# A change to a kernel

A Trainium2 kernel in raw Bass. Each change is traced through the code before it is run; then its result is given, and at the end why.

## The inputs

From the reference program:

~~~python
kernel_name = 'mk_seq_preln_d1_jaxref_r8_45be99'
~~~

The reference program's inputs, by name, type and shape:

~~~text
L0_attn_x: float32 [4, 512, 256]
L0_attn_Wq: float32 [256, 2048]
L0_attn_Wk: float32 [256, 512]
L0_attn_Wv: float32 [256, 512]
L0_attn_Wo: float32 [2048, 256]
L0_attn_gq: float32 [128]
L0_attn_gk: float32 [128]
L0_ffn_w_router: float32 [8, 256]
L0_ffn_wg: float32 [8, 640, 256]
L0_ffn_wu: float32 [8, 640, 256]
L0_ffn_wd: float32 [8, 256, 640]
L0_ffn_sg: float32 [2, 640, 256]
L0_ffn_su: float32 [2, 640, 256]
L0_ffn_sd: float32 [2, 256, 640]
~~~

## The kernel

This version passes the check below. Parts that the changes do not touch are left out, as marked.

~~~python
import concourse.bass as bass
from concourse import mybir
from contextlib import ExitStack
from math import sqrt
F32 = mybir.dt.float32
F32R = mybir.dt.float32r
ALU = mybir.AluOpType
ACT = mybir.ActivationFunctionType
AX = mybir.AxisListType
P = 128
BATCH, SEQ, HID = 4, 512, 256
HEADS, KV, D = 16, 4, 128
GROUP = HEADS // KV
QT = SEQ // P
KT = HID // P
TILES = BATCH * QT
GW = GROUP * D
STEPS = QT * KV
LAG = 2
RAW = 6
# ... lines 21 to 36 stand in the diff
        def sb(name, shape, dt=F32):
            return ctx.enter_context(nc.sbuf_tensor(name, shape, dt))
        def bank(name):
            return ctx.enter_context(nc.psum_tensor(name, [P, 512], F32))
        def sem(name):
            return ctx.enter_context(nc.semaphore(name))
        def f32(ap):
            return ap.bitcast(F32)
        KV_COLS, ALL_COLS = 2 * KV * D, (2 * KV + HEADS) * D
        w_hi, w_lo = sb("w_hi", [P, KT, ALL_COLS], F32R), sb("w_lo", [P, KT, ALL_COLS], F32R)
        wo_hi, wo_lo = sb("wo_hi", [P, HEADS, HID], F32R), sb("wo_lo", [P, HEADS, HID], F32R)
        kT_hi, kT_lo = sb("kT_hi", [P, KV, SEQ], F32R), sb("kT_lo", [P, KV, SEQ], F32R)
        v_hi, v_lo = sb("v_hi", [P, QT, KV * D], F32R), sb("v_lo", [P, QT, KV * D], F32R)
        x_tok = sb("x_tok", [P, QT, HID])
        xn = sb("xn", [P, HID])
        xnT_hi, xnT_lo = sb("xnT_hi", [P, 2, HID], F32R), sb("xnT_lo", [P, 2, HID], F32R)
        k_tok, kn = sb("k_tok", [P, KV * D]), sb("kn", [P, KV * D])
        q_tok = sb("q_tok", [P, 2, GW])
# ... lines 55 to 67 stand in the diff
        rq, rstd = sb("rq", [P, KV + 1, GROUP]), sb("rstd", [P, 2])
        rowmax, nbias = sb("rowmax", [P, STEPS, GROUP]), sb("nbias", [P, STEPS, GROUP])
        rowsum, rinv = sb("rowsum", [P, STEPS, GROUP]), sb("rinv", [P, STEPS, GROUP])
        raw = probs[:, :, :, :].rearrange("p a h s -> p (a h s)").rearrange("p (r c) -> p r c", r=RAW)
        shared = [bank("shared0"), bank("shared1")]
        scores = [bank("scores0"), bank("scores1"), bank("scores2")]
        flip = [bank("flip0"), bank("flip1")]
        mixed = bank("mixed")
        s_const, s_zero = sem("s_const"), sem("s_zero")
# ... lines 77 to 83 stand in the diff
        s_xnT, s_kT, s_v, s_qT = sem("s_xnT"), sem("s_kT"), sem("s_v"), sem("s_qT")
        s_sq, s_ssq, s_rms_eps, s_rms = sem("s_sq"), sem("s_ssq"), sem("s_rms_eps"), sem("s_rms")
        s_kn = sem("s_kn")
        s_scores, s_max, s_nbias, s_exp, s_rinv, s_probs = (
            sem("s_scores"), sem("s_max"), sem("s_nbias"), sem("s_exp"), sem("s_rinv"), sem("s_probs"))
        s_flip, s_pT_hi, s_pT = sem("s_flip"), sem("s_pT_hi"), sem("s_pT")
# ... lines 90 to 99 stand in the diff
                return w_hi[:, k, c:c + 1024], w_lo[:, k, c:c + 1024]
            h = (n - 6) * 4
            return (wo_hi[:, h:h + 4, :].rearrange("p h n -> p (h n)"),
                    wo_lo[:, h:h + 4, :].rearrange("p h n -> p (h n)"))
        @block.sync
        def _(sp):
            for free in s_stored:
                sp.sem_inc(free, 32)
            for i in range(QT):
                sp.dma_start(x_tok[:, i, :], x[i * P:(i + 1) * P, :]).then_inc(s_x[i], 16)
# ... lines 110 to 148 left out
        def _(pool):
# ... lines 150 to 160 left out
            pool.affine_select(out=diagonal, in_=diagonal, compare_op=ALU.is_ge, fill=NEG,
                               base=0, pattern=[[-1, P]], channel_multiplier=1).then_inc(s_const, 1)
            def layernorm_scale(n):
                pool.wait_ge(s_eps, n)
                pool.tensor_tensor(rstd[:, 0:1], mv_eps[:, 0:1], power[:, 0:1], ALU.pow).then_inc(s_rstd, 1)
            def rms_scale(slot, n):
                pool.wait_ge(s_rms_eps, n)
                pool.tensor_tensor(rq[:, slot, :], ssq_eps[:, :], power[:, :], ALU.pow).then_inc(s_rms, 1)
            layernorm_scale(1)
# ... lines 170 to 219 stand in the diff
                elif kind == "V":
                    nc.scalar.activation(v_hi[:, i, :], src[:, :], ACT.Copy).then_inc(s_hi, 1)
                elif kind == "QT":
                    nc.scalar.activation(qT_hi[:, g % 2, :], src[:, :], ACT.Copy).then_inc(s_hi, 1)
                elif kind == "KT":
# ... lines 225 to 296 stand in the diff
            def split_weights(n):
                dve.wait_ge(s_w_hi, n + 1)
                high, lo_ = piece_parts(n)
                low(lo_, raw[:, n % RAW, :], high, s_w_lo)
            def layernorm_stats(src, n):
                nc.vector.bn_stats(stats[:, :], src).then_inc(s_bn, 1)
                dve.wait_ge(s_bn, n)
                hold()
                nc.vector.bn_aggr(mv[:, 0:2], stats[:, :]).then_inc(s_var, 1)
                dve.wait_ge(s_var, n)
                nc.vector.tensor_scalar(mv_eps[:, 0:1], mv[:, 1:2], 1e-5, None, ALU.add).then_inc(s_eps, 1)
            def layernorm_apply(out_, src, n, sem_):
                dve.wait_ge(s_rstd, n)
                nc.vector.tensor_scalar(out_, src, mv[:, 0:1], rstd[:, 0:1],
                                        ALU.subtract, ALU.mult).then_inc(sem_, 1)
            def sum_squares(slot, parity, n):
                dve.wait_ge(s_sq, n)
                nc.vector.tensor_reduce(ssq[:, slot, :],
# ... lines 315 to 325 stand in the diff
                                        k_tok[:, :].rearrange("p (g d) -> p g d", d=D),
                                        rq[:, KV, :].unsqueeze(2).to_broadcast([P, KV, D]),
                                        ALU.mult).then_inc(s_kn, 1)
            def fill(kind, i, g, n, parity, hi):
                src = shared[parity]
                if kind in ("K", "Q"):
                    dve.wait_ge(s_fill, n + 1)
                    tok = k_tok[:, :] if kind == "K" else q_tok[:, g % 2, :]
                    nc.vector.tensor_copy(tok, src[:, :]).then_inc(s_drain, 1)
                    return
                dve.wait_ge(s_hi, hi)
                if kind == "XT":
                    low(xnT_lo[:, i % 2, :], src[:, 0:HID], xnT_hi[:, i % 2, :], s_drain)
                elif kind == "V":
                    low(v_lo[:, i, :], src[:, :], v_hi[:, i, :], s_drain)
                elif kind == "QT":
                    low(qT_lo[:, g % 2, :], src[:, :], qT_hi[:, g % 2, :], s_drain)
                elif kind == "KT":
                    s = i % QT * P
                    nc.vector.scalar_tensor_tensor(
# ... lines 346 to 352 stand in the diff
            nc.vector.scalar_tensor_tensor(out=gscale[:, :], in0=gains[:, 0:1], scalar=1.0 / sqrt(D),
                                           in1=gains[:, 1:2], op0=ALU.mult, op1=ALU.mult).then_inc(s_gscale, 1)
            dve.wait_ge(s_gscale, 1)
            dve.wait_ge(s_x[0], 16)
            layernorm_stats(x_tok[:, 0, :], 1)
            dve.wait_ge(s_const, 8)
# ... lines 359 to 471 stand in the diff
                nc.tensor.matmul(out_, a_lo, b_hi, start=first, stop=False)
                nc.tensor.matmul(out_, a_hi, b_lo, start=False, stop=False)
                return nc.tensor.matmul(out_, a_hi, b_hi, start=False, stop=last)
            def project(out_, parity, c):
                for k in range(KT):
                    last = product(out_, xnT_hi[:, parity, k * P:(k + 1) * P], xnT_lo[:, parity, k * P:(k + 1) * P],
                                   w_hi[:, k, c:c + 512], w_lo[:, k, c:c + 512], k == 0, k == KT - 1)
                return last
            def turn(out_, src, tiles):
# ... lines 481 to 493 stand in the diff
                elif kind == "Q":
                    last = project(to, i % 2, KV_COLS + g * GW)
                elif kind == "KT":
                    pe.wait_ge(s_kn, tile)
                    last = turn(to, kn, KV)
# ... lines 499 to 588 stand in the diff
ROWS = BT * P
PAIRS = [(0, 2), (2, 2), (4, 1)]
PAIR_AT = [0, 2 * KT * 2 * P, 2 * KT * 4 * P]
DOWN_AT = 2 * KT * INNER
WCOLS = DOWN_AT + IT * HID
LAST_AT = WCOLS - HID
PIECE_AT = PAIR_AT + [DOWN_AT, LAST_AT, WCOLS]
PIECES_E = len(PIECE_AT) - 1
META = EXPERTS + 1
WIDE = HID + META
SHARED, SHARED_BLOCKS = 2, BATCH * SEQ // ROWS
TOP = 2
BLOCKS = TOP * BATCH * SEQ // ROWS + EXPERTS - 1
# ... lines 602 to 610 left out
    for first, count in PAIRS:
        cols = slice(first * P, (first + count) * P)
# ... lines 613 to 615 left out
def build_experts(nc, packed, wr, out, x2_dram, x2n_dram, slots_dram):
    ctx = ExitStack()
    with ctx:
        def sb(name, shape, dt=F32):
            return ctx.enter_context(nc.sbuf_tensor(name, shape, dt))
        def bank(name):
            return ctx.enter_context(nc.psum_tensor(name, [P, 512], F32))
        def sem(name):
            return ctx.enter_context(nc.semaphore(name))
        def f32(ap):
            return ap.bitcast(F32)
# ... lines 627 to 637 left out
        before, ones = sb("before", [P, P]), sb("ones", [P, P])
        wr_sb = sb("wr_sb", [P, KT, EXPERTS])
        wr_hi, wr_lo = sb("wr_hi", [P, KT, EXPERTS], F32R), sb("wr_lo", [P, KT, EXPERTS], F32R)
        TE = [P, TILES, EXPERTS]
        score, first_of, second_of = sb("score", TE), sb("first_of", TE), sb("second_of", TE)
        tmp, count, place = sb("tmp", TE), sb("count", TE), sb("place", TE)
# ... lines 644 to 647 left out
        slot_f, slot = sb("slot_f", [P, TOP, TILES]), sb("slot", [P, TOP, TILES], mybir.dt.int32)
# ... lines 649 to 680 left out
        s_w_hi, s_w = sem("e_w_hi"), sem("e_w")
# ... lines 682 to 685 left out
        s_y, s_res, s_stored = sem("e_y"), sem("e_res"), sem("e_stored")
# ... lines 687 to 894 left out
            def step(ins):
                steps[0] += 1
                ins.then_inc(s_rt, 1)
                dve.wait_ge(s_rt, steps[0])
            def low(out_, src, hi, s):
                nc.vector.tensor_tensor(out_, src, f32(hi), ALU.subtract).then_inc(s, 1)
# ... lines 901 to 1087 left out
            def product(out_, a_hi, a_lo, b_hi, b_lo, first, last):
                nc.tensor.matmul(out_, a_lo, b_hi, start=first, stop=False)
                nc.tensor.matmul(out_, a_hi, b_lo, start=False, stop=False)
                return nc.tensor.matmul(out_, a_hi, b_hi, start=False, stop=last)
# ... lines 1092 to 1220 left out
    def scratch(name, rows, columns=HID):
# ... lines 1222 to 1231 left out
    x2, x2n, slots = scratch("x2_dram", tokens), scratch("x2n_dram", tokens), scratch("slots_dram", BLOCKS * ROWS, WIDE)
# ... lines 1233 to 1236 left out
~~~

## The check

Each version is built for the chip and then run in the instruction-level simulator with its race detector on. The run must end, and the outputs must be finite and agree with the reference within bounds. A version can fail by a data race, a semaphore race, a deadlock, NaN or inf, wrong values, a read of memory that it has not written, or a refusal by the build. The simulator fills memory that was never written with NaN and refuses most reads of bytes that still belong to an earlier tile.

## Change 1, to the kernel above

~~~diff
--- before.py
+++ after.py
@@ -21,16 +21,46 @@
 NEG = -1.0e30
 def lookahead(i, g):
     if g == 0:
-        return [("V", i, 0), ("Q", i, 2), ("QT", i, 1)]
+        return ([("V", i, 0)] if i else []) + [("Q", i, 2), ("QT", i, 1)]
     if g == 1:
         return [("XT", i + 1, 0), ("Q", i, 3), ("QT", i, 2)]
     if g == 2:
-        first = [("WO", i - 1, 0)] if i else []
-        return first + [("K", i + 1, 0), ("Q", i + 1, 0), ("QT", i, 3)]
+        return [("WO", i - 1, 0)] + ([] if i else [("V", i, 0)]) + [("K", i + 1, 0), ("Q", i + 1, 0), ("QT", i, 3)]
     return [("KT", i + 1, 0), ("Q", i + 1, 1), ("QT", i + 1, 0)]
 FIRST_FILLS = [("XT", 0, 0), ("K", 0, 0), ("Q", 0, 0), ("KT", 0, 0), ("Q", 0, 1), ("QT", 0, 0)]
-FILLS = 1 + sum(len(lookahead(i, g)) for i in range(QT) for g in range(KV))
-PT_FILLS = KV * QT * (QT + 1) // 2
+NFIRST = len(FIRST_FILLS)
+HIGH_FILLS = ("XT", "V", "QT", "KT")
+def fills_before(u, kinds=("XT", "V", "QT", "KT", "K", "Q", "WO")):
+    return sum(kind in kinds for v in range(u) for kind, _, _ in lookahead(v // KV, v % KV))
+def flips_before(u):
+    return sum(v // KV + 1 for v in range(u))
+FILLS, HIGHS, SQUARES, FLIPS = fills_before(STEPS), fills_before(STEPS, HIGH_FILLS), fills_before(STEPS, ("K", "Q")), flips_before(STEPS)
+NORMS = 2 * QT
+assert FILLS % 2 == 0 and FLIPS % 2 == 0
+HIGHS0, SQUARES0, NORMS0 = 3, 3, 1
+PEEL = KV
+def count(batch, per_batch, within):
+    reg, after = batch
+    return reg * per_batch + after * per_batch + within
+def before_step(batch, u, back):
+    reg, after = batch
+    if u >= back:
+        return batch, u - back
+    if isinstance(reg, int) and reg + after == 0:
+        return None
+    return (reg, after - 1), u - back + STEPS
+def all_steps(engine, step):
+    for u in range(PEEL):
+        step((0, 0), u)
+    with engine.Fori(0, BATCH - 1) as b:
+        for u in range(PEEL, STEPS):
+            step((b, 0), u)
+        for u in range(PEEL):
+            step((b, 1), u)
+    for u in range(PEEL, STEPS):
+        step((0, BATCH - 1), u)
+def norms_before(u):
+    return (u + 1) // 2
 def build_attention(nc, x, wq, wk, wv, wo, gq, gk, x_next, x2_dram, x2n_dram, slots_dram, out):
     ctx = ExitStack()
     with ctx:
@@ -55,13 +85,15 @@
         squares = sb("squares", [P, 2, GW])
         qT_hi, qT_lo = sb("qT_hi", [P, 2, GW], F32R), sb("qT_lo", [P, 2, GW], F32R)
         probs = sb("probs", [P, LAG + 1, GROUP, SEQ])
+        probs_first = sb("probs_first", [P, GROUP, P])
         pT_hi, pT_lo = sb("pT_hi", [P, QT, GW], F32R), sb("pT_lo", [P, QT, GW], F32R)
         oT_hi, oT_lo = sb("oT_hi", [P, HEADS * P], F32R), sb("oT_lo", [P, HEADS * P], F32R)
-        x2, x2n = sb("x2", [P, 2, HID]), sb("x2n", [P, 2, HID])
+        rows_out = sb("rows_out", [P, 4 * HID])
+        x2, x2n = (rows_out[:, c:c + 2 * HID].rearrange("p (t n) -> p t n", n=HID) for c in (0, 2 * HID))
         ident, mask = sb("ident", [P, P]), sb("mask", [P, SEQ])
         power = sb("power", [P, GROUP])
         gains, gscale = sb("gains", [P, 2]), sb("gscale", [P, 1])
-        empty = sb("empty", [P, BT, WIDE])
+        empty = rows_out[:, 0:BT * WIDE].rearrange("p (a n) -> p a n", a=BT)
         junk = sb("junk", [P, 96])
         stats, mv, mv_eps = sb("stats", [P, 6]), sb("mv", [P, 4]), sb("mv_eps", [P, 2])
         ssq, ssq_eps = sb("ssq", [P, KV + 1, GROUP]), sb("ssq_eps", [P, GROUP])
@@ -77,7 +109,7 @@
         s_x = [sem(f"s_x{i}") for i in range(QT)]
         s_raw = [sem(f"s_raw{i}") for i in range(RAW)]
         s_gain, s_gscale = sem("s_gain"), sem("s_gscale")
-        s_w_hi, s_w_lo = sem("s_w_hi"), sem("s_w_lo")
+        s_w_hi, s_w_lo, s_wo_lo = sem("s_w_hi"), sem("s_w_lo"), sem("s_wo_lo")
         s_bn, s_var, s_eps, s_rstd, s_xn = sem("s_bn"), sem("s_var"), sem("s_eps"), sem("s_rstd"), sem("s_xn")
         s_fill, s_drain = sem("s_fill"), sem("s_drain")
         s_hi = sem("s_hi")
@@ -90,10 +122,11 @@
         s_mixed, s_oT_hi, s_oT = sem("s_mixed"), sem("s_oT_hi"), sem("s_oT")
         s_x2n, s_stored = sem("s_x2n"), [sem("s_stored0"), sem("s_stored1")]
         CREDIT = 4
-        NFIRST = len(FIRST_FILLS)
-        STAT = 5 * QT
+        def probs_of(u, h):
+            n_keys = (u // KV + 1) * P
+            return probs[:, (u - 1) % (LAG + 1), h, 0:n_keys] if u else probs_first[:, h, :]
         block = ctx.enter_context(nc.Block())
-        PIECES = 10
+        PIECES, POOL_PIECES = 10, 6
         def piece_parts(n):
             if n < 6:
                 k, c = n % 2, n // 2 * 1024
@@ -170,50 +203,37 @@
             rms_scale(KV, 1)
             rms_scale(0, 2)
             rms_scale(1, 3)
+            for n in range(POOL_PIECES, PIECES):
+                pool.wait_ge(s_w_hi, n + 1)
+                high, lo_ = piece_parts(n)
+                pool.tensor_tensor(lo_, raw[:, n % RAW, :], f32(high), ALU.subtract).then_inc(s_wo_lo, 1)
             with pool.Fori(0, BATCH) as b:
-                ln, st = 1, 3
                 def small_scales(u):
-                    nonlocal ln, st
                     i, g = u // KV, u % KV
-                    if g == 0 or (g == 2 and i > 0):
-                        ln += 1
-                        layernorm_scale(b * 2 * QT + ln)
+                    squares_now = b * SQUARES + SQUARES0 + fills_before(u, ("K", "Q"))
+                    if g % 2 == 0:
+                        layernorm_scale(b * NORMS + NORMS0 + norms_before(u) + 1)
                     if g == 2:
-                        st += 1
-                        rms_scale(KV, b * STAT + st)
-                    st += 1
-                    rms_scale((g + 2) % KV, b * STAT + st)
-                for i in range(QT):
-                    for g in range(KV):
-                        u = i * KV + g
-                        n_keys = (i + 1) * P
-                        if u:
-                            small_scales(u - 1)
-                        for h in range(GROUP):
-                            if h % 2 == 0:
-                                pool.wait_ge(s_rinv, b * 2 * STEPS + 2 * u + h // 2 + 1)
-                            row = probs[:, u % (LAG + 1), h, 0:n_keys]
-                            scale = rinv[:, u, h:h + 1].to_broadcast([P, n_keys])
-                            pool.tensor_tensor(row, row, scale, ALU.mult).then_inc(s_probs, 1)
+                        rms_scale(KV, squares_now + 1)
+                    rms_scale((g + 2) % KV, squares_now + 1 + (g == 2))
+                for u in range(STEPS):
+                    if u:
+                        small_scales(u - 1)
+                    for h in range(GROUP):
+                        if h % 2 == 0:
+                            pool.wait_ge(s_rinv, b * 2 * STEPS + 2 * u + h // 2 + 1)
+                        row = probs_of(u, h)
+                        scale = rinv[:, u, h:h + 1].to_broadcast([P, (u // KV + 1) * P])
+                        pool.tensor_tensor(row, row, scale, ALU.mult).then_inc(s_probs, 1)
                 small_scales(STEPS - 1)
-                ln += 1
-                layernorm_scale(b * 2 * QT + ln)
+            layernorm_scale(BATCH * NORMS + NORMS0 + 1)
         @block.scalar
         def _(act):
             def split_weights(n):
                 act.wait_ge(s_raw[n % RAW], 32 * (n // RAW + 1))
                 nc.scalar.activation(piece_parts(n)[0], raw[:, n % RAW, :], ACT.Copy).then_inc(s_w_hi, 1)
-            def fill(kind, i, g, n, sq):
-                src = shared[n_of[0] % 2]
-                if kind in ("K", "Q"):
-                    tok = k_tok[:, :] if kind == "K" else q_tok[:, g % 2, :]
-                    act.wait_ge(s_drain, n + 1)
-                    if sq is not None:
-                        act.wait_ge(s_ssq, sq - 1)
-                    nc.scalar.activation(squares[:, n_of[1] % 2, :], tok, ACT.Square).then_inc(s_sq, 1)
-                    return
-                if kind == "WO":
-                    return
+            def fill(kind, i, g, n, parity):
+                src = shared[parity]
                 act.wait_ge(s_fill, n + 1)
                 if kind == "XT":
                     nc.scalar.activation(xnT_hi[:, i % 2, :], src[:, 0:HID], ACT.Copy).then_inc(s_hi, 1)
@@ -225,72 +245,78 @@
                     s = i % QT * P
                     nc.scalar.activation(kT_hi[:, :, s:s + P], src[:, :].rearrange("p (g k) -> p g k", g=KV),
                                          ACT.Copy, scale=gscale[:, 0:1]).then_inc(s_hi, 1)
-            n_of = [0, 0]
+            def square(kind, g, n, squared, parity):
+                tok = k_tok[:, :] if kind == "K" else q_tok[:, g % 2, :]
+                act.wait_ge(s_drain, n + 1)
+                if not isinstance(squared, int) or squared >= 2:
+                    act.wait_ge(s_ssq, squared - 1)
+                nc.scalar.activation(squares[:, parity, :], tok, ACT.Square).then_inc(s_sq, 1)
             for n in range(4):
                 split_weights(n)
             act.wait_ge(s_gscale, 1)
+            squared = 0
             for n, (kind, i, g) in enumerate(FIRST_FILLS):
-                n_of[0] = n
-                fill(kind, i, g, n, n_of[1] if n_of[1] >= 2 else None)
-                n_of[1] += kind in ("K", "Q")
-            for n in range(4, PIECES):
+                if kind in HIGH_FILLS:
+                    fill(kind, i, g, n, n % 2)
+                else:
+                    square(kind, g, n, squared, squared % 2)
+                    squared += 1
+                if n == 2:
+                    split_weights(4)
+                if n == 4:
+                    split_weights(5)
+            for n in range(POOL_PIECES, PIECES):
                 split_weights(n)
-            with act.Fori(0, BATCH) as b:
-                n, sq, t = NFIRST, 3, 0
-                def flip_hi(j):
-                    nonlocal t
-                    t += 1
-                    act.wait_ge(s_flip, b * PT_FILLS + t)
-                    nc.scalar.activation(pT_hi[:, j, :], flip[(t - 1) % 2][:, :], ACT.Copy).then_inc(s_pT_hi, 1)
-                def exps(u, pair):
-                    n_keys = (u // KV + 1) * P
-                    act.wait_ge(s_nbias, b * 2 * STEPS + 2 * u + pair + 1)
-                    for h in (2 * pair, 2 * pair + 1):
-                        row = probs[:, u % (LAG + 1), h, 0:n_keys]
-                        nc.scalar.activation(row, row, ACT.Exp, bias=nbias[:, u, h:h + 1],
-                                             scale=rq[:, u % KV, h:h + 1],
-                                             accum_out=rowsum[:, u, h:h + 1]).then_inc(s_exp, 1)
-                def mixed_hi(u):
-                    act.wait_ge(s_mixed, b * STEPS + u + 1)
-                    g = u % KV
-                    nc.scalar.activation(oT_hi[:, g * GW:(g + 1) * GW], mixed[:, :],
-                                         ACT.Copy).then_inc(s_oT_hi, 1)
-                for i in range(QT):
-                    for g in range(KV):
-                        u = i * KV + g
-                        keys = (u - LAG) // KV + 1
-                        exps(u, 0)
-                        for j in range(min(2, keys)):
-                            flip_hi(j)
-                        todo = lookahead(i, g)
-                        if todo[0][0] in ("K", "Q", "WO"):
-                            exps(u, 1)
-                        later = []
-                        for m, (kind, ti, tg) in enumerate(todo):
-                            if kind in ("K", "Q"):
-                                later.append((kind, ti, tg, n))
-                            else:
-                                n_of[0] = n
-                                fill(kind, ti, tg, b * FILLS + n, None)
-                            n += 1
-                            if m == 0 and kind not in ("K", "Q", "WO"):
-                                exps(u, 1)
-                        for j in range(2, keys):
-                            flip_hi(j)
-                        for kind, ti, tg, at in later:
-                            n_of[1] = sq
-                            fill(kind, ti, tg, b * FILLS + at, b * STAT + sq)
-                            sq += 1
-                        if u >= LAG:
-                            mixed_hi(u - LAG)
-                for u in range(STEPS - LAG, STEPS):
-                    for j in range(QT):
-                        flip_hi(j)
-                    mixed_hi(u)
+            def exps(batch, u, pair):
+                act.wait_ge(s_nbias, count(batch, 2 * STEPS, 2 * u + pair + 1))
+                for h in (2 * pair, 2 * pair + 1):
+                    row = probs_of(u, h)
+                    nc.scalar.activation(row, row, ACT.Exp, bias=nbias[:, u, h:h + 1],
+                                         scale=rq[:, u % KV, h:h + 1],
+                                         accum_out=rowsum[:, u, h:h + 1]).then_inc(s_exp, 1)
+            def flip_hi(batch, u, j):
+                t = flips_before(u) + j
+                act.wait_ge(s_flip, count(batch, FLIPS, t + 1))
+                nc.scalar.activation(pT_hi[:, j, :], flip[t % 2][:, :], ACT.Copy).then_inc(s_pT_hi, 1)
+            def mixed_hi(batch, u):
+                act.wait_ge(s_mixed, count(batch, STEPS, u + 1))
+                g = u % KV
+                nc.scalar.activation(oT_hi[:, g * GW:(g + 1) * GW], mixed[:, :], ACT.Copy).then_inc(s_oT_hi, 1)
+            def step(batch, u):
+                mixing = before_step(batch, u, LAG)
+                keys = mixing[1] // KV + 1 if mixing else 0
+                exps(batch, u, 0)
+                for j in range(min(2, keys)):
+                    flip_hi(*mixing, j)
+                todo = lookahead(u // KV, u % KV)
+                if todo[0][0] not in HIGH_FILLS:
+                    exps(batch, u, 1)
+                for m, (kind, i, g) in enumerate(todo):
+                    n = NFIRST + fills_before(u) + m
+                    if kind in HIGH_FILLS:
+                        fill(kind, i, g, count(batch, FILLS, n), n % 2)
+                    if m == 0 and kind in HIGH_FILLS:
+                        exps(batch, u, 1)
+                for j in range(2, keys):
+                    flip_hi(*mixing, j)
+                squared = SQUARES0 + fills_before(u, ("K", "Q"))
+                for m, (kind, i, g) in enumerate(todo):
+                    if kind in ("K", "Q"):
+                        square(kind, g, count(batch, FILLS, NFIRST + fills_before(u) + m),
+                               count(batch, SQUARES, squared), squared % 2)
+                        squared += 1
+                if mixing:
+                    mixed_hi(*mixing)
+            all_steps(act, step)
+            for u in range(STEPS - LAG, STEPS):
+                for j in range(QT):
+                    flip_hi((0, BATCH - 1), u, j)
+                mixed_hi((0, BATCH - 1), u)
         @block.vector
         def _(dve):
+            holds = [0]
             def hold():
-                nc.vector.memset(junk[0:1, holds[0]:holds[0] + 1], 0.0)
+                nc.vector.memset(junk[0:1, holds[0] % 96:holds[0] % 96 + 1], 0.0)
                 holds[0] += 1
             def low(out_, src, high, sem_):
                 nc.vector.tensor_tensor(out_, src, f32(high), ALU.subtract).then_inc(sem_, 1)
@@ -315,11 +341,10 @@
                                         squares[:, parity, :].rearrange("p (h d) -> p h d", d=D),
                                         AX.X, ALU.add).then_inc(s_ssq, 1)
                 dve.wait_ge(s_ssq, n)
-                if n_rms[0]:
+                if not isinstance(n, int) or n > 1:
                     dve.wait_ge(s_rms, n - 1)
                 nc.vector.tensor_scalar(ssq_eps[:, :], ssq[:, slot, :], 1.0 / D, 1e-6,
                                         ALU.mult, ALU.add).then_inc(s_rms_eps, 1)
-                n_rms[0] = 1
             def normalise_keys(n_stat, n):
                 dve.wait_ge(s_rms, n_stat)
                 nc.vector.tensor_tensor(kn[:, :].rearrange("p (g d) -> p g d", d=D),
@@ -346,7 +371,6 @@
                         out=kT_lo[:, :, s:s + P], in0=src[:, :].rearrange("p (g k) -> p g k", g=KV),
                         scalar=gscale[:, 0:1], in1=f32(kT_hi[:, :, s:s + P]),
                         op0=ALU.mult, op1=ALU.subtract).then_inc(s_drain, 1)
-            n_rms, holds = [0], [0]
             for s_ring in (s_max, s_pT, s_oT):
                 dve.sem_inc(s_ring, CREDIT)
             dve.wait_ge(s_gain, 32)
@@ -359,113 +383,122 @@
             layernorm_apply(xn[:, :], x_tok[:, 0, :], 1, s_xn)
             for n in range(4):
                 split_weights(n)
-            hi, sq = 0, 0
+            highs, squared = 0, 0
             for n, (kind, i, g) in enumerate(FIRST_FILLS):
-                hi += kind in ("XT", "QT", "KT")
-                fill(kind, i, g, n, n % 2, hi)
+                highs += kind in HIGH_FILLS
+                fill(kind, i, g, n, n % 2, highs)
                 if kind in ("K", "Q"):
-                    sq += 1
-                    sum_squares(KV if kind == "K" else g, (sq - 1) % 2, sq)
+                    squared += 1
+                    sum_squares(KV if kind == "K" else g, (squared - 1) % 2, squared)
                     if kind == "K":
                         normalise_keys(1, 1)
-            for n in range(4, PIECES):
-                split_weights(n)
-            with dve.Fori(0, BATCH) as b:
-                n, hi, sq, t, ln = NFIRST, 3, 3, 0, 1
-                def row_max(u, h):
-                    n_keys, p = (u // KV + 1) * P, u * GROUP + h
-                    dve.wait_ge(s_scores, b * GROUP * STEPS + p + 1)
+                if n == 2:
+                    split_weights(4)
+                if n == 4:
+                    split_weights(5)
+            dve.wait_ge(s_wo_lo, PIECES - POOL_PIECES)
+            def row_max(batch, u, h):
+                n_keys, p = (u // KV + 1) * P, u * GROUP + h
+                dve.wait_ge(s_scores, count(batch, GROUP * STEPS, p + 1))
+                hold()
+                nc.vector.tensor_tensor_reduce(
+                    out=probs_of(u, h), in0=scores[p % 3][:, 0:n_keys],
+                    in1=mask[:, SEQ - n_keys:SEQ], scale=1.0, scalar=-3.0e38, op0=ALU.add, op1=ALU.max,
+                    accum_out=rowmax[:, u, h:h + 1]).then_inc(s_max, 1)
+            def exp_bias(batch, u, pair):
+                cols = slice(2 * pair, 2 * pair + 2)
+                dve.wait_ge(s_max, count(batch, GROUP * STEPS, CREDIT + u * GROUP + 2 * pair + 2))
+                if pair == 0:
+                    dve.wait_ge(s_rms, count(batch, SQUARES, 2 + u + u // KV))
+                nc.vector.scalar_tensor_tensor(
+                    out=nbias[:, u, cols], in0=rowmax[:, u, cols], scalar=-1.0,
+                    in1=rq[:, u % KV, cols], op0=ALU.mult, op1=ALU.mult).then_inc(s_nbias, 1)
+            def row_inverse(batch, u, pair):
+                cols = slice(2 * pair, 2 * pair + 2)
+                dve.wait_ge(s_exp, count(batch, GROUP * STEPS, u * GROUP + 2 * pair + 2))
+                nc.vector.reciprocal(rinv[:, u, cols], rowsum[:, u, cols]).then_inc(s_rinv, 1)
+            def flip_low(batch, u, j):
+                t = flips_before(u) + j
+                dve.wait_ge(s_pT_hi, count(batch, FLIPS, t + 1))
+                low(pT_lo[:, j, :], flip[t % 2][:, :], pT_hi[:, j, :], s_pT)
+            def mixed_low(batch, u):
+                g = u % KV
+                dve.wait_ge(s_oT_hi, count(batch, STEPS, u + 1))
+                low(oT_lo[:, g * GW:(g + 1) * GW], mixed[:, :], oT_hi[:, g * GW:(g + 1) * GW], s_oT)
+            def residual(batch, i, n, parity, norm):
+                dve.wait_ge(s_fill, n + 1)
+                dve.wait_ge(s_zero, 3 * 16)
+                dve.wait_ge(s_stored[i % 2], count(batch, QT * 16, (i // 2 + 1) * 32))
+                nc.vector.tensor_tensor(x2[:, i % 2, :], shared[parity][:, 0:HID], x_tok[:, i, :],
+                                        ALU.add).then_inc(s_drain, 1)
+                dve.wait_ge(s_drain, n + 1)
+                hold()
+                layernorm_stats(x2[:, i % 2, :], norm)
+            def step(batch, u):
+                i, g = u // KV, u % KV
+                mixing, mixed_ = before_step(batch, u, LAG), before_step(batch, u, LAG + 1)
+                keys = mixing[1] // KV + 1 if mixing else 0
+                finished = before_step(batch, u, KV)
+                norm = NORMS0 + norms_before(u)
+                row_max(batch, u, 0)
+                row_max(batch, u, 1)
+                exp_bias(batch, u, 0)
+                if mixed_:
+                    mixed_low(*mixed_)
+                row_max(batch, u, 2)
+                row_max(batch, u, 3)
+                exp_bias(batch, u, 1)
+                if g == 1:
+                    layernorm_apply(xn[:, :], x_tok[:, (i + 1) % QT, :], count(batch, NORMS, norm), s_xn)
+                if g == 3:
+                    if finished:
+                        layernorm_apply(x2n[:, (i - 1) % 2, :], x2[:, (i - 1) % 2, :],
+                                        count(batch, NORMS, norm), s_x2n)
+                    else:
+                        dve.wait_ge(s_rstd, norm)
+                    normalise_keys(count(batch, SQUARES, SQUARES0 + fills_before(u, ("K", "Q"))),
+                                   count(batch, QT, i + 2))
+                row_inverse(batch, u, 0)
+                for j in range(min(2, keys)):
+                    flip_low(*mixing, j)
+                sums, highs = [], HIGHS0 + fills_before(u, HIGH_FILLS)
+                squared = SQUARES0 + fills_before(u, ("K", "Q"))
+                for m, (kind, ti, tg) in enumerate(lookahead(i, g)):
+                    n = NFIRST + fills_before(u) + m
+                    at = count(batch, FILLS, n)
+                    if kind == "WO" and finished:
+                        residual(finished[0], ti % QT, at, n % 2, count(batch, NORMS, norm + 1))
+                    elif kind == "WO":
+                        dve.wait_ge(s_drain, at)
+                        dve.sem_inc(s_drain, 1)
+                        dve.sem_inc(s_eps, 1)
+                    else:
+                        highs += kind in HIGH_FILLS
+                        fill(kind, ti, tg, at, n % 2, count(batch, HIGHS, highs))
+                    if m == 0:
+                        row_inverse(batch, u, 1)
+                    if kind in ("K", "Q"):
+                        squared += 1
+                        sums.append((KV if kind == "K" else tg, (squared - 1) % 2, count(batch, SQUARES, squared)))
+                for j in range(2, keys):
+                    flip_low(*mixing, j)
+                for slot, parity, at in sums:
+                    sum_squares(slot, parity, at)
+                if g == 0:
+                    nx = (i + 1) % QT
+                    dve.wait_ge(s_x[nx], count(batch, 16, 16 + (16 if i + 1 == QT else 0)))
                     hold()
-                    nc.vector.tensor_tensor_reduce(
-                        out=probs[:, u % (LAG + 1), h, 0:n_keys], in0=scores[p % 3][:, 0:n_keys],
-                        in1=mask[:, SEQ - n_keys:SEQ], scale=1.0, scalar=-3.0e38, op0=ALU.add, op1=ALU.max,
-                        accum_out=rowmax[:, u, h:h + 1]).then_inc(s_max, 1)
-                def exp_bias(u, pair):
-                    cols = slice(2 * pair, 2 * pair + 2)
-                    dve.wait_ge(s_max, b * GROUP * STEPS + CREDIT + u * GROUP + 2 * pair + 2)
-                    if pair == 0:
-                        dve.wait_ge(s_rms, b * STAT + rms_before(u))
-                    nc.vector.scalar_tensor_tensor(
-                        out=nbias[:, u, cols], in0=rowmax[:, u, cols], scalar=-1.0,
-                        in1=rq[:, u % KV, cols], op0=ALU.mult, op1=ALU.mult).then_inc(s_nbias, 1)
-                def rms_before(u):
-                    return 2 + u + u // KV
-                def row_inverse(u, pair):
-                    cols = slice(2 * pair, 2 * pair + 2)
-                    dve.wait_ge(s_exp, b * GROUP * STEPS + u * GROUP + 2 * pair + 2)
-                    nc.vector.reciprocal(rinv[:, u, cols], rowsum[:, u, cols]).then_inc(s_rinv, 1)
-                def flip_low(j):
-                    nonlocal t
-                    t += 1
-                    dve.wait_ge(s_pT_hi, b * PT_FILLS + t)
-                    low(pT_lo[:, j, :], flip[(t - 1) % 2][:, :], pT_hi[:, j, :], s_pT)
-                def mixed_low(u):
-                    g = u % KV
-                    dve.wait_ge(s_oT_hi, b * STEPS + u + 1)
-                    low(oT_lo[:, g * GW:(g + 1) * GW], mixed[:, :], oT_hi[:, g * GW:(g + 1) * GW], s_oT)
-                def residual(i, n, parity):
-                    nonlocal ln
-                    dve.wait_ge(s_fill, n + 1)
-                    dve.wait_ge(s_stored[i % 2], b * QT * 16 + (i // 2 + 1) * 32)
-                    nc.vector.tensor_tensor(x2[:, i % 2, :], shared[parity][:, 0:HID], x_tok[:, i, :],
-                                            ALU.add).then_inc(s_drain, 1)
-                    dve.wait_ge(s_drain, n + 1)
-                    hold()
-                    ln += 1
-                    layernorm_stats(x2[:, i % 2, :], b * 2 * QT + ln)
-                for i in range(QT):
-                    for g in range(KV):
-                        u = i * KV + g
-                        keys = (u - LAG) // KV + 1
-                        row_max(u, 0)
-                        row_max(u, 1)
-                        exp_bias(u, 0)
-                        if u > LAG:
-                            mixed_low(u - LAG - 1)
-                        row_max(u, 2)
-                        row_max(u, 3)
-                        exp_bias(u, 1)
-                        if g == 1:
-                            layernorm_apply(xn[:, :], x_tok[:, (i + 1) % QT, :], b * 2 * QT + ln, s_xn)
-                        if g == 3 and i > 0:
-                            layernorm_apply(x2n[:, (i - 1) % 2, :], x2[:, (i - 1) % 2, :],
-                                            b * 2 * QT + ln, s_x2n)
-                        if g == 3:
-                            normalise_keys(b * STAT + sq, b * QT + i + 2)
-                        row_inverse(u, 0)
-                        for j in range(min(2, keys)):
-                            flip_low(j)
-                        rms, inverted = [], False
-                        for kind, ti, tg in lookahead(i, g):
-                            hi += kind in ("XT", "V", "QT", "KT")
-                            if kind == "WO":
-                                residual(ti, b * FILLS + n, n % 2)
-                            else:
-                                fill(kind, ti, tg, b * FILLS + n, n % 2, b * 7 * QT + hi)
-                            n += 1
-                            if not inverted:
-                                row_inverse(u, 1)
-                                inverted = True
-                            if kind in ("K", "Q"):
-                                sq += 1
-                                rms.append((KV if kind == "K" else tg, (sq - 1) % 2, b * STAT + sq))
-                        for j in range(2, keys):
-                            flip_low(j)
-                        for slot, parity, count in rms:
-                            sum_squares(slot, parity, count)
-                        if g == 0:
-                            ln += 1
-                            nx = (i + 1) % QT
-                            dve.wait_ge(s_x[nx], b * 16 + 16 + (16 if i + 1 == QT else 0))
-                            hold()
-                            layernorm_stats(x_tok[:, nx, :], b * 2 * QT + ln)
-                mixed_low(STEPS - LAG - 1)
-                for u in range(STEPS - LAG, STEPS):
-                    for j in range(QT):
-                        flip_low(j)
-                    mixed_low(u)
-                residual(QT - 1, b * FILLS + n, n % 2)
-                layernorm_apply(x2n[:, (QT - 1) % 2, :], x2[:, (QT - 1) % 2, :], b * 2 * QT + ln, s_x2n)
+                    layernorm_stats(x_tok[:, nx, :], count(batch, NORMS, norm + 1))
+            all_steps(dve, step)
+            final = (0, BATCH - 1)
+            mixed_low(final, STEPS - LAG - 1)
+            for u in range(STEPS - LAG, STEPS):
+                for j in range(QT):
+                    flip_low(final, u, j)
+                mixed_low(final, u)
+            norm = BATCH * NORMS + NORMS0 + 1
+            residual(final, QT - 1, NFIRST + BATCH * FILLS, NFIRST % 2, norm)
+            layernorm_apply(x2n[:, (QT - 1) % 2, :], x2[:, (QT - 1) % 2, :], norm, s_x2n)
         @block.tensor
         def _(pe):
             def product(out_, a_hi, a_lo, b_hi, b_lo, first, last):
@@ -481,13 +514,13 @@
                 for j in range(tiles):
                     last = nc.tensor.transpose(out_[:, j * P:(j + 1) * P], src[:, j * P:(j + 1) * P], ident[:, :])
                 return last
-            def fill(kind, i, g, parity, tile):
+            def fill(kind, i, g, parity, tile, xt_drained):
                 to = shared[parity][:, :]
                 if kind == "XT":
                     pe.wait_ge(s_xn, tile)
                     last = turn(to, xn, KT)
                 elif kind == "K":
-                    pe.wait_ge(s_drain, n_xt[0])
+                    pe.wait_ge(s_drain, xt_drained)
                     last = project(to, i % 2, 0)
                 elif kind == "V":
                     last = project(to, i % 2, KV * D)
@@ -499,90 +532,88 @@
                 elif kind == "QT":
                     last = turn(to, q_tok[:, g % 2, :], GROUP)
                 last.then_inc(s_fill, 1)
-            n_xt = [0]
             pe.wait_ge(s_const, 8)
             for n, (kind, i, g) in enumerate(FIRST_FILLS):
                 if n >= 2:
                     pe.wait_ge(s_drain, n - 1)
                 if kind == "K":
                     pe.wait_ge(s_w_lo, 2)
-                    n_xt[0] = 1
                 if kind == "Q":
                     pe.wait_ge(s_w_lo, 4)
-                fill(kind, i, g, n % 2, 1)
-            pe.wait_ge(s_w_lo, PIECES)
-            with pe.Fori(0, BATCH) as b:
-                n, t = NFIRST, 0
-                def scores_of(u, h):
-                    i, g = u // KV, u % KV
-                    n_keys, p = (i + 1) * P, u * GROUP + h
-                    to = scores[p % 3][:, 0:n_keys]
-                    if h == 0:
-                        pe.wait_ge(s_drain, b * FILLS + drained_before(u))
-                    before = p - 3 if p >= 3 else {0: -1, 1: -3, 2: -2}[p]
-                    pe.wait_ge(s_max, b * GROUP * STEPS + CREDIT + before + 1)
-                    cols = slice(h * P, (h + 1) * P)
-                    product(to, qT_hi[:, g % 2, cols], qT_lo[:, g % 2, cols],
-                            kT_hi[:, g, 0:n_keys], kT_lo[:, g, 0:n_keys], True, True).then_inc(s_scores, 1)
-                def drained_before(u):
-                    return NFIRST + sum(len(lookahead(v // KV, v % KV)) for v in range(u))
-                def flip_tile(u, j):
-                    nonlocal t
-                    if j == 0:
-                        pe.wait_ge(s_probs, b * GROUP * STEPS + (u + 1) * GROUP)
-                    pe.wait_ge(s_pT, b * PT_FILLS + CREDIT + t - 1)
-                    for h in range(GROUP):
-                        last = nc.tensor.transpose(flip[t % 2][:, h * P:(h + 1) * P],
-                                                   probs[:, u % (LAG + 1), h, j * P:(j + 1) * P], ident[:, :])
-                    last.then_inc(s_flip, 1)
-                    t += 1
-                def mix(u, j, flips):
-                    i, g = u // KV, u % KV
-                    if j == 0:
-                        pe.wait_ge(s_oT, b * STEPS + CREDIT + u)
-                    pe.wait_ge(s_pT, b * PT_FILLS + CREDIT + flips)
-                    cols = slice(g * D, (g + 1) * D)
-                    last = product(mixed[:, :], v_hi[:, j, cols], v_lo[:, j, cols],
-                                   pT_hi[:, j, :], pT_lo[:, j, :], j == 0, j == i)
-                    if j == i:
-                        last.then_inc(s_mixed, 1)
-                def attend(u, first):
-                    for j in range(u // KV + 1):
-                        if j + 2 <= u // KV:
-                            flip_tile(u, j + 2)
-                        mix(u, j, first + j + 1)
-                def project_out(i, n, parity):
-                    pe.wait_ge(s_drain, n - 1)
-                    pe.wait_ge(s_oT, b * STEPS + CREDIT + (i + 1) * KV)
-                    for h in range(HEADS):
-                        rows = slice(h * P, (h + 1) * P)
-                        last = product(shared[parity][:, 0:HID], oT_hi[:, rows], oT_lo[:, rows],
-                                       wo_hi[:, h, :], wo_lo[:, h, :], h == 0, h == HEADS - 1)
-                    last.then_inc(s_fill, 1)
-                for i in range(QT):
-                    for g in range(KV):
-                        u = i * KV + g
-                        for h in range(GROUP):
-                            scores_of(u, h)
-                        first = t
-                        for j in range(min(2, (u - LAG) // KV + 1)):
-                            flip_tile(u - LAG, j)
-                        for kind, ti, tg in lookahead(i, g):
-                            if kind == "WO":
-                                project_out(ti, b * FILLS + n, n % 2)
-                            else:
-                                pe.wait_ge(s_drain, b * FILLS + n - 1)
-                                n_xt[0] = b * FILLS + n - 2
-                                fill(kind, ti, tg, n % 2, b * QT + ti + 1)
-                            n += 1
-                        if u >= LAG:
-                            attend(u - LAG, first)
-                for u in range(STEPS - LAG, STEPS):
-                    first = t
-                    flip_tile(u, 0)
-                    flip_tile(u, 1)
-                    attend(u, first)
-                project_out(QT - 1, b * FILLS + n, n % 2)
+                fill(kind, i, g, n % 2, 1, 1)
+            pe.wait_ge(s_w_lo, POOL_PIECES)
+            def scores_of(batch, u, h):
+                g = u % KV
+                n_keys, p = (u // KV + 1) * P, u * GROUP + h
+                to = scores[p % 3][:, 0:n_keys]
+                if h == 0:
+                    pe.wait_ge(s_drain, count(batch, FILLS, NFIRST + fills_before(u)))
+                user = p - 3 if p >= 3 else {0: -1, 1: -3, 2: -2}[p]
+                pe.wait_ge(s_max, count(batch, GROUP * STEPS, CREDIT + user + 1))
+                cols = slice(h * P, (h + 1) * P)
+                product(to, qT_hi[:, g % 2, cols], qT_lo[:, g % 2, cols],
+                        kT_hi[:, g, 0:n_keys], kT_lo[:, g, 0:n_keys], True, True).then_inc(s_scores, 1)
+            def flip_tile(batch, u, j):
+                t = flips_before(u) + j
+                if j == 0:
+                    pe.wait_ge(s_probs, count(batch, GROUP * STEPS, (u + 1) * GROUP))
+                pe.wait_ge(s_pT, count(batch, FLIPS, CREDIT + t - 1))
+                for h in range(GROUP):
+                    last = nc.tensor.transpose(flip[t % 2][:, h * P:(h + 1) * P],
+                                               probs_of(u, h)[:, j * P:(j + 1) * P], ident[:, :])
+                last.then_inc(s_flip, 1)
+            def mix(batch, u, j):
+                i, g = u // KV, u % KV
+                if j == 0:
+                    pe.wait_ge(s_oT, count(batch, STEPS, CREDIT + u))
+                pe.wait_ge(s_pT, count(batch, FLIPS, CREDIT + flips_before(u) + j + 1))
+                cols = slice(g * D, (g + 1) * D)
+                last = product(mixed[:, :], v_hi[:, j, cols], v_lo[:, j, cols],
+                               pT_hi[:, j, :], pT_lo[:, j, :], j == 0, j == i)
+                if j == i:
+                    last.then_inc(s_mixed, 1)
+            def attend(batch, u):
+                for j in range(u // KV + 1):
+                    if j + 2 <= u // KV:
+                        flip_tile(batch, u, j + 2)
+                    mix(batch, u, j)
+            def project_out(batch, i, n, parity):
+                pe.wait_ge(s_drain, n - 1)
+                pe.wait_ge(s_oT, count(batch, STEPS, CREDIT + (i + 1) * KV))
+                for h in range(HEADS):
+                    rows = slice(h * P, (h + 1) * P)
+                    last = product(shared[parity][:, 0:HID], oT_hi[:, rows], oT_lo[:, rows],
+                                   wo_hi[:, h, :], wo_lo[:, h, :], h == 0, h == HEADS - 1)
+                last.then_inc(s_fill, 1)
+            def step(batch, u):
+                i, g = u // KV, u % KV
+                mixing, finished = before_step(batch, u, LAG), before_step(batch, u, KV)
+                for h in range(GROUP):
+                    scores_of(batch, u, h)
+                if mixing:
+                    for j in range(min(2, mixing[1] // KV + 1)):
+                        flip_tile(*mixing, j)
+                for m, (kind, ti, tg) in enumerate(lookahead(i, g)):
+                    n = NFIRST + fills_before(u) + m
+                    at = count(batch, FILLS, n)
+                    if kind == "WO" and finished:
+                        project_out(finished[0], ti % QT, at, n % 2)
+                    elif kind == "WO":
+                        pe.wait_ge(s_fill, at)
+                        pe.sem_inc(s_fill, 1)
+                    else:
+                        pe.wait_ge(s_drain, count(batch, FILLS, n - 1))
+                        fill(kind, ti, tg, n % 2, count(batch, QT, ti + 1),
+                             count(batch, FILLS, n - 2))
+                if mixing:
+                    attend(*mixing)
+            all_steps(pe, step)
+            final = (0, BATCH - 1)
+            for u in range(STEPS - LAG, STEPS):
+                flip_tile(final, u, 0)
+                flip_tile(final, u, 1)
+                attend(final, u)
+            project_out(final, QT - 1, NFIRST + BATCH * FILLS, NFIRST % 2)
 EXPERTS, INNER = 8, 640
 IT = INNER // P
 BT = 2
~~~

### Trace

1. The hunks, in order:
 - Constants: `lookahead` moves V of tile 0 from step 0 to step 2 and gives step 2 a leading `WO` even for i=0. New helpers `fills_before`, `flips_before`, `count`, `before_step`, `all_steps`, `norms_before`; NORMS = 8.
 - Buffers: adds `probs_first`; `x2`, `x2n` and `empty` become views of `rows_out`.
 - Semaphores: adds `s_wo_lo`.
 - `probs_of` maps step 0 to `probs_first` and other steps to slot (u-1)%3; POOL_PIECES = 6.
 - Pool: takes the low halves of pieces 6..9; its counts are rewritten.
 - ACT: `square` is separated from `fill`; pieces 4 and 5 move into the first fills; steps run through `all_steps`.
 - DVE: `hold` wraps at 96; the `sum_squares` guard changes; step bodies are rewritten; `residual` waits on `s_zero`. An unfinished WO only increments `s_drain` and `s_eps`.
 - PE: K's drain count becomes an argument, the weight wait becomes 6, and an unfinished WO only increments `s_fill`.

2. Space. `probs_first` adds 4*128*4 = 2048 bytes per partition. `rows_out` is 4096 bytes, equal to the old x2 plus x2n. The separate `empty` of 2*265*4 = 2120 bytes disappears. The net is 72 bytes less. The `empty` view needs 530 of 1024 columns, so it fits.

3. Counts per batch. Steps of tile 0 hold 2+3+5+3 = 13 fills; other tiles hold 3+3+4+3 = 13. FILLS = 52, even. FLIPS = 4*(1+2+3+4) = 40, even. HIGHS = 4 XT + 4 V + 16 QT + 4 KT = 28, the old 7*QT. SQUARES = 20, the old STAT. Parities are therefore stable across batches.

4. Weights. Does any reader meet an unready piece? Pieces 0..5 cover all 3072 columns of `w`. PE takes K at columns 0..511 after `s_w_lo` 2, Q at columns 1024..2047 after `s_w_lo` 4, and the rest after `pe.wait_ge(s_w_lo, POOL_PIECES)`. DVE splits pieces 4 and 5 after first fills 2 and 4; ACT does its part at the same places, so neither waits in a circle. `wo_lo` is written by Pool, a subtract with SBUF operands only, which GpSimd can reach. DVE waits `s_wo_lo` 4 before the first `row_max`, and PE reaches WO only through later DVE increments. That also keeps `probs` writes behind the raw reads of ACT and Pool. The DMA lines for the raw ring are left out.

5. V of tile 0 now fills at step 2, and `attend` of step 0 runs at PE step 2. Is `v_lo` ready? `mix` waits on `s_pT`, whose increment comes from `flip_low` before the fills, so that wait alone does not show it. The list is WO, V, K, Q, QT. Before Q, PE executes `pe.wait_ge(s_drain, count(batch, FILLS, n - 1))`, with n = nV+2. That demands nV+1 drains, which includes V. The read is ordered. V reads xnT parity 0 while XT(1) wrote parity 1, so its source is intact.

6. First trips at batch 0. `before_step((0,0), 2, KV)` has u < back, reg = 0 and after = 0, so it returns None: step 2's WO is the dummy. PE waits `s_fill` at its count and increments. DVE runs:
 `dve.wait_ge(s_drain, at)`, `dve.sem_inc(s_drain, 1)`, `dve.sem_inc(s_eps, 1)`.
 Is the `s_eps` increment ordered? Its value 2 was consumed by Pool, and DVE waited for `s_rstd` 2 at step 1, so yes. Pool's third scale reads a stale but written `mv_eps`, and DVE at step 3 runs `dve.wait_ge(s_rstd, norm)` with norm = 1+2 = 3. That part holds.

7. The layernorm ring has more semaphores than `s_eps`. The unchanged body reads:
 `nc.vector.bn_stats(stats[:, :], src).then_inc(s_bn, 1)`, `dve.wait_ge(s_bn, n)`, then `bn_aggr(...).then_inc(s_var, 1)`, `dve.wait_ge(s_var, n)`.
 Does the dummy also advance `s_bn` and `s_var`? It does not.
 - Prologue: n=1, `s_bn` becomes 1.
 - Step 0: norm = 1+0, call with n=2, `s_bn` becomes 2.
 - Step 2: dummy; `s_bn` stays 2, `s_var` stays 2, `s_eps` goes to 3.
 - Step 4 (g=0, first trip of the Fori, b=0): norm = NORMS0 + norms_before(4) = 1+2 = 3, call with n=4. `bn_stats` raises `s_bn` to 3, and `dve.wait_ge(s_bn, 4)` follows.

8. Could another increment close the gap? Every DVE line is printed between listing and diff, and only `layernorm_stats` touches `s_bn`. In the old numbering the prologue's single call preceded a loop with exactly 8 calls per batch (4 for x, 3 for WO with i>0, 1 final), so `s_bn` equalled n each time without a dummy. The printed Pool, ACT and PE changes do not name it. The omitted sync and Pool setup lines are unchanged and had no need to raise it. DVE's next increment of `s_bn` lies behind this same wait in its own stream, so DVE stops for ever.

9. Does everything reach step 4? ACT's exps and Pool's scales for steps 0..3 use counts matching DVE's: `rms_scale` at squares 4, 5, then 6 and 7 at step 2; `exp_bias` waits 2, 3, 4, 5. The step-3 `normalise_keys` waits for `s_rms` 7, met by Pool's step 2. PE's `s_max` credits are as before. Slot reuse at step 4 (slot 0, last used by step 1) is behind step 3's `flip_low` of step 1, hence behind the transposes. Nothing stops or races earlier on the printed lines.

10. Remaining places. `residual` waits `s_zero` 48 before overwriting the `empty` view; its producers are left out. Its first real call is at step 6, after the stop. `count` as a module function is shadowed only locally in `build_experts`. Cross-batch `before_step((b,1), u, back)` yields (b,0), u-back+16, which is right.

11. Weighing: the missing `s_bn`/`s_var` increments in the dummy WO are met on every schedule at batch 0, step 4. DVE waits for 4 with the value 3; the other engines then starve on `s_eps`, `s_drain` and `s_max`. The `s_zero` count stays unseen and comes later. The forecast is a deadlock.

Verdict before the run: it deadlocks (chance of passing: 3 in 100).

### Result

The version deadlocked.

~~~text
DeadlockException: Deadlock detected!
simulate(): machine quiescent with 19 timeline(s) still parked — deadlock:
  core 0 I-1782: parked on SemWait { wait: SyncWait { sync_type: semaphore, id: 117, ant_name: Some("s_bn"), wait_mode: sem_ge_reg, wait_value: None, wait_reg: Some("DVE_tmp_1779") }, receive_overhead_ns: 7 }
  core 0 I-269: parked on SemWait { wait: SyncWait { sync_type: semaphore, id: 119, ant_name: Some("s_eps"), wait_mode: sem_ge_reg, wait_value: None, wait_reg: Some("Pool_tmp_266") }, receive_overhead_ns: 35 }
  core 0 I-3780: parked on SemWait { wait: SyncWait { sync_type: semaphore, id: 135, ant_name: Some("s_max"), wait_mode: sem_ge_reg, wait_value: None, wait_reg: Some("PE_tmp_3777") }, receive_overhead_ns: 29 }
[cut]
~~~

## Trying a fix

Steps 7 and 8 found this. In the message, DVE is parked on `s_bn` (I-1782), Pool on `s_eps` (I-269) and PE on `s_max` (I-3780); the rest is cut. The dummy `WO` must also raise `s_bn` and `s_var`.

~~~diff
--- before.py
+++ after.py
@@ -472,4 +472,6 @@
                         dve.wait_ge(s_drain, at)
                         dve.sem_inc(s_drain, 1)
+                        dve.sem_inc(s_bn, 1)
+                        dve.sem_inc(s_var, 1)
                         dve.sem_inc(s_eps, 1)
                     else:
~~~

With the dummy counted, `s_bn` and `s_var` stand at 3 after step 2, reach 4 at step 4, gain 8 per batch and end at 34, the final `norm`. DVE alone waits on both and has passed its waits for 2, so the increments should not race. The risk lies in what the stop hid: the `s_zero` count of 48, whose producers are left out, and the batch edges, where `residual` of tile 3 now runs in the next batch. A pass is likelier than not. Chance of passing: 84 in 100.

The patched version passed the check.

The run confirms that `s_bn` and `s_var` were the missing counts and the check found no second fault behind the stop; the patched version was not run on a chip. The patch cures the fault with two increments on DVE and gives up no part of the change. "now runs in the next batch" holds for the first three batches only: the last tile 3 is finished after `all_steps`. "DVE alone waits on both" rests partly on left-out Pool and sync lines.

## Why change 1 failed

The rule comes from the code: a wait for an absolute count needs every numbered event to increment its semaphore, and `norms_before` numbers the dummy as well. Before the change there was no dummy, and `ln` advanced once per real call, so the number and the increments could not part. A chip would hang as well by the same count (not run).

The trace in hindsight. The forecast was right. Step 7 decided it; step 8 found no other DVE increment and rested partly on left-out sync and Pool lines, which the deadlock bears out. One side remark is false, step 10: "shadowed only locally in `build_experts`". The indented `for first, count in PAIRS:` before that function also binds `count`; this is harmless to attention. Step 11's list of waits is not exact either: ACT stops on `s_nbias` at step 5, which it leaves out, and on the printed lines no engine is left waiting on `s_drain`. The recounts of 13 fills per tile, 52, 40, 28 and 20, and of 72 bytes saved, hold. The doubt of step 10 on `s_zero`, whose producers are left out, is settled for the simulator by the patched version, which keeps `dve.wait_ge(s_zero, 3 * 16)`.

To carry over. When a skipped event is replaced by bare semaphore increments so that later absolute counts stay uniform, list every semaphore the real event raises, those inside its helpers too, and check the next numbered call against each.
